# A change to a kernel

A Trainium2 kernel in raw Bass. Each change is traced through the code before it is run; then its result is given, and at the end why.

## The inputs

From the reference program:

~~~python
kernel_name = 'mk_adj_resnorm_d4_adj_r2_ac0af1'
~~~

The reference program's inputs, by name, type and shape:

~~~text
x: float32 [16, 512, 256]
adj: float32 [512, 512]
L0_gnn_weight: float32 [256, 256]
L0_gnn_bias: float32 [256]
L1_gnn_w_qkv: float32 [256, 768]
L1_gnn_w_proj: float32 [256, 256]
L1_gnn_b_proj: float32 [256]
L1_gnn_ln_gamma: float32 [256]
L1_gnn_ln_beta: float32 [256]
L2_gnn_w3_w: float32 [256, 512]
L2_gnn_w3_b: float32 [256]
L2_gnn_u3_w: float32 [256, 256]
L2_gnn_u3_b: float32 [256]
L2_gnn_w4_w: float32 [256, 512]
L2_gnn_w4_b: float32 [256]
L2_gnn_w5_w: float32 [256, 512]
L2_gnn_w5_b: float32 [256]
L2_gnn_u5_w: float32 [256, 256]
L2_gnn_u5_b: float32 [256]
L3_gnn_Wq: float32 [256, 256]
L3_gnn_bq: float32 [256]
L3_gnn_Wk: float32 [256, 256]
L3_gnn_bk: float32 [256]
L3_gnn_Wv: float32 [256, 256]
L3_gnn_bv: float32 [256]
L3_gnn_Wo: float32 [256, 256]
L3_gnn_bo: float32 [256]
~~~

## The kernel

This version passes the check below. Parts that the changes do not touch are left out, as marked.

~~~python
from contextlib import ExitStack
import concourse.bass as bass
from concourse import mybir
F32 = mybir.dt.float32
F32R = mybir.dt.float32r
BF16 = mybir.dt.bfloat16
ALU = mybir.AluOpType
ACT = mybir.ActivationFunctionType
AX_X = mybir.AxisListType.X
P = 128
BANKS = 8
STREAMS = 2
LN_EPS = 1e-5
MASKED = 3e38
FAR = 1e9
GRU_STEPS = 3
LEAD = 3
P_RING = 4
SPARE = 32
HI, LO = 0, 1
class Signal:
    def __init__(self, sem, steps):
        self.sem, self.steps, self.next = sem, list(steps), 0
    def at(self, step, it):
        return it * len(self.steps) + self.steps.index(step) + 1
    def raised_by(self, instruction, step):
        assert self.steps[self.next] == step, (self.sem, self.steps[self.next], step)
        self.next = (self.next + 1) % len(self.steps)
        instruction.then_inc(self.sem, 1)
def attention_step(layer, t, tiles, per_group):
    step = [("attend", layer, "scores", t + LEAD)] if t + LEAD < tiles else []
    step.append(("attend", layer, "transpose", t))
    if t % per_group == 2 and t >= per_group:
        step.append(("attend", layer, "values", t // per_group - 1))
    if t == tiles - 1:
        step.append(("attend", layer, "values", t // per_group))
    return step
def weave(steps, chain):
    out, n = [], 0
    for unit, follow in chain:
        if unit:
            out.append(unit)
        for step in steps[n:n + follow]:
            out += step
        n += follow
    for step in steps[n:]:
        out += step
    return out
def adj_resnorm_kernel(nc, x, adj, w0, b0, wqkv, wproj, bproj, gamma, beta, w3, w3b, u3, u3b, w4, w4b,
                       w5, w5b, u5, u5b, wq, bq, wk, bk, wv, bv, wo, bo, out):
    B, N, D = x.shape
    H = 8
    HD = D // H
    NT = N // P
    FT = D // P
    HG = P // HD
    G = H // HG
    HALVES = 2
    QH = N // HALVES
    QT = QH // P
    PASSES = B // STREAMS
    SCALE = float(HD) ** -0.5
    GROUP = HG * QT
    GROUPS = G * HALVES
    TILES = GROUPS * GROUP
    ALL = STREAMS * TILES
    js = range(STREAMS)
    def head(j):
        return [(("scale", j), 0), (("ax", j), 1), (("w0", j), 3), (("norm0", j), 2), (("x1T", j), 2),
                (("qkv", 1, j), 0)]
    def gated(j):
        chain = [(("proj1", j), 2), (("norm_o", j), 2), (("norm1", j), 2), (("x2T", j), 1)]
        for s in range(GRU_STEPS):
            chain += [(("adj_h", s, j), 0), (("gates", s, j), 1), (("update", s, j), 1), (("blend", s, 0, j), 1),
                      (("blend", s, 1, j), 1), (("hT", s, j), 1)]
        return chain + [(None, 1), (("norm2", j), 2), (("x3T", j), 1), (("qkv", 3, j), 0)]
    steps = {n: [attention_step(n, t, ALL, GROUP) for t in range(ALL)] for n in (1, 3)}
    ahead = {n: [("attend", n, "scores", t) for t in range(LEAD)] for n in (1, 3)}
    SCHEDULE = [unit for unit, _ in head(0)] + ahead[1]
    SCHEDULE += weave(steps[1][:TILES], head(1))
    SCHEDULE += weave(steps[1][TILES:], [(None, 3)] + gated(0))
    SCHEDULE += ahead[3]
    SCHEDULE += weave(steps[3][:TILES], gated(1))
    SCHEDULE += weave(steps[3][TILES:], [(None, 3), (("proj3", 0), 3), (("norm3", 0), 0)])
    SCHEDULE += [("proj3", 1), ("norm3", 1)]
    on_bank = [[] for _ in range(BANKS)]
    bank_of, is_open, at = {}, set(), 0
    def take(*name):
        nonlocal at
        while at in is_open:
            at = (at + 1) % BANKS
        on_bank[at].append(name)
        bank_of[name] = at
        at = (at + 1) % BANKS
    for unit in SCHEDULE:
        kind, j = unit[0], unit[-1]
        if kind in ("ax", "x1T", "x2T", "x3T", "w0", "proj1", "proj3"):
# ... lines 98 to 103 left out
        elif kind in ("adj_h", "hT"):
# ... lines 105 to 112 left out
    col, at = {}, 0
# ... lines 114 to 116 left out
    WC = at
    PLAIN = col["w3"]
    x_v = x.rearrange("b (t p) d -> b p t d", p=P)
    out_v = out.rearrange("b (t p) d -> b p t d", p=P)
    with ExitStack() as ctx:
        def sb(name, shape, dt=F32):
            return ctx.enter_context(nc.sbuf_tensor(name, shape, dt))
        def sem(name):
            return ctx.enter_context(nc.semaphore(name))
        bank = [ctx.enter_context(nc.psum_tensor(f"bank{i}", [P, 512], F32)) for i in range(BANKS)]
        W = sb("W", [P, 2, FT, WC], F32R)
        adjT = sb("adjT", [P, 2, NT, N], F32R)
        mask1 = sb("mask1", [P, NT, N], BF16)
        mask3 = sb("mask3", [P, NT, N])
        rows = sb("rows", [P, 6, D])
        cols = sb("cols", [P, 7, FT])
        ident = sb("ident", [P, P])
        dinv = sb("dinv", [P, 3, NT])
        power = sb("power", [P, NT])
        eps = sb("eps", [P, NT])
        ones = sb("ones", [P, QT * HG])
        spare = sb("spare", [P, SPARE])
        res = [sb(f"res{j}", [P, NT, D]) for j in js]
        vh = [sb(f"vh{j}", [P, NT * D]) for j in js]
        feat = [sb(f"feat{j}", [P, 2, FT, N], F32R) for j in js]
        qn = [sb(f"qn{j}", [P, 2, 2 * N], F32R) for j in js]
        ka = [sb(f"ka{j}", [P, 2, FT, N], F32R) for j in js]
        stats = [sb(f"stats{j}", [P, NT, 6]) for j in js]
        mv = [sb(f"mv{j}", [P, NT, 2]) for j in js]
        rstd = [sb(f"rstd{j}", [P, NT]) for j in js]
        gate_z32 = sb("gate_z32", [P, FT, N])
        gate_t32 = sb("gate_t32", [P, FT, N])
        PT = sb("PT", [P, 2 * HG * NT * QH])
        probs = sb("probs", [P, P_RING, N])
        least = sb("least", [P, P_RING])
        sums = sb("sums", [P, 2, QT * HG])
        recip = sb("recip", [P, 2, QT * HG])
        rsum = sb("rsum", [P, QT, HG * HD])
        o32 = sb("o32", [P, 2, QH])
        pt_v = PT[:, :].rearrange("p (b h k q) -> p b h k q", b=2, h=HG, k=NT)
        v_v = [vh[j][:, :].rearrange("p (t d) -> p t d", t=NT) for j in js]
        h_v = [vh[j][:, :].rearrange("p (f n) -> p f n", f=FT) for j in js]
        nat = [qn[j][:, :, :].rearrange("p s (t d) -> p s t d", t=NT) for j in js]
        q_v = [qn[j][:, :, :].rearrange("p s (g n) -> p s g n", g=G) for j in js]
        tz, tr, hv = [gate_z32] * STREAMS, [gate_t32] * STREAMS, [gate_t32] * STREAMS
        raw = PT[:, 0:FT * PLAIN].rearrange("p (k c) -> p k c", k=FT)
        raw_w = [PT[:, FT * PLAIN + i * FT * 2 * D:FT * PLAIN + (i + 1) * FT * 2 * D]
                 .rearrange("p (o c) -> p o c", o=FT) for i in range(3)]
        raw_u = [res[1][:, 0:FT, :], res[1][:, FT:2 * FT, :]]
        adj_n = probs
        def wide(r, n):
            return rows[:, r:r + 1, :].broadcast_to([P, n, D])
        full = [sem(f"bank{i}_full") for i in range(BANKS)]
        x_loaded = [sem(f"x_loaded{j}") for j in js]
        stored = [sem(f"stored{j}") for j in js]
        raw_loaded = sem("raw_loaded")
# ... lines 173 to 192 left out
        pairs = [f"{n}{tp}" for n in norms for tp in range(NT // 2)]
        def signals(name, steps):
            return [Signal(sem(f"{name}{j}"), steps) for j in js]
        nat_hi = signals("nat_hi", nat_steps)
# ... lines 197 to 201 left out
        qk_lo = signals("qk_lo", qk_steps[1] + a_steps + qk_steps[3])
# ... lines 203 to 216 left out
        groups_all = [f"{n}.{g}" for n in (1, 3) for g in range(STREAMS * GROUPS)]
        summed = signals("summed", [f"{n}{t}" for n in ("n0", "n1", "n2", "n3") for t in range(NT)])
        shifted = Signal(sem("shifted"), tiles_all)
        exped = Signal(sem("exped"), tiles_all)
        pt_act = Signal(sem("pt_act"), [f"{n}.{t}" for n in (1, 3) for t in range(0, STREAMS * TILES, 2)])
        pt_dve = Signal(sem("pt_dve"), [f"{n}.{t}" for n in (1, 3) for t in range(1, STREAMS * TILES, 2)])
        recip_ready = Signal(sem("recip_ready"), groups_all)
        rsum_ready = Signal(sem("rsum_ready"), groups_all)
        rb_ready = Signal(sem("rb_ready"), groups_all)
        o32_ready = Signal(sem("o32_ready"), groups_all)
        def last_read(kind, *at):
            if kind in ("ax", "x1T", "x2T", "x3T"):
                return feat_lo[at[0]], f"{kind[:2]}{at[1]}"
# ... lines 230 to 249 left out
        def place(*name):
            return bank[bank_of[name]]
        def wait_free(pe, it, *name):
            uses = on_bank[bank_of[name]]
            n = uses.index(name)
            if n:
                sig, step = last_read(*uses[n - 1])
                pe.wait_ge(sig.sem, sig.at(step, it))
        def fill(instruction, *name):
            instruction.then_inc(full[bank_of[name]], 1)
        def wait_full(eng, it, *name):
            uses = on_bank[bank_of[name]]
            eng.wait_ge(full[bank_of[name]], it * len(uses) + uses.index(name) + 1)
        def tile_of(t):
            j, r = divmod(t, TILES)
            gh, r = divmod(r, GROUP)
            h, q = divmod(r, QT)
            return j, gh // HALVES, gh % HALVES, h, q
        block = ctx.enter_context(nc.Block())
        RAW_LOADS = 16 * (1 + 3 + 2 + 7 + 6 + 7)
        PREP_SPLIT = 18
        PREP_DVE = PREP_SPLIT + NT + 5
        DVE_MARKS = STREAMS * (5 * NT + NT + NT // 2 + GRU_STEPS * 2 * FT)
        @block.sync
        def _(sp):
            def raw_load(dst, src, **how):
                sp.dma_start(dst, src, **how).then_inc(raw_loaded, 16)
            raw_load(adj_n[:, :, :], adj.rearrange("(t p) m -> p t m", p=P))
            for i, w in enumerate((w3, w4, w5)):
                raw_load(raw_w[i], w.rearrange("(o p) c -> p o c", p=P))
            for i, w in enumerate((u3, u5)):
                raw_load(raw_u[i], w.rearrange("(o p) c -> p o c", p=P))
            for name, w in (("w0", w0), ("q1", wqkv), ("o1", wproj), ("q3", wq), ("k3", wk), ("v3", wv), ("o3", wo)):
                c = col[name]
                raw_load(raw[:, :, c:c + w.shape[1]], w.rearrange("(k p) c -> p k c", p=P))
            for i, b in enumerate((b0, bproj, gamma, beta, bv, bo)):
                raw_load(rows[:, i, :], b.partition_broadcast(P))
            for i, b in enumerate((bq, bk, w3b, u3b, w4b, w5b, u5b)):
                raw_load(cols[:, i, :], b.rearrange("(f p) -> p f", p=P),
                         allow_slow_non_contiguous=True)
            sp.wait_ge(prep_dve, PREP_DVE)
            def load(j, it):
                sp.dma_start(res[j][:, :, :], x_v[it * STREAMS + j]).then_inc(x_loaded[j], 16)
            def store(j, it):
                sp.wait_ge(norm_ready[j].sem, norm_ready[j].at(f"n3{NT - 1}", it))
                sp.dma_start(out_v[it * STREAMS + j], res[j][:, :, :]).then_inc(stored[j], 16)
            for j in js:
                load(j, 0)
            with sp.Fori(1, PASSES) as it:
                for j in js:
                    store(j, it - 1)
                    sp.wait_ge(stored[j], it * 16)
                    load(j, it)
            for j in js:
                store(j, PASSES - 1)
            for j in js:
                sp.wait_ge(stored[j], PASSES * 16)
        @block.gpsimd
        def _(pool):
            pool.memset(ident[:, :], 0.0).then_inc(prep_pool, 1)
            pool.memset(power[:, :], -0.5).then_inc(prep_pool, 1)
            pool.memset(eps[:, :], LN_EPS).then_inc(prep_pool, 1)
            pool.memset(ones[:, :], 1.0).then_inc(prep_pool, 1)
            pool.wait_ge(prep_pool, 4)
            pool.affine_select(out=ident[:, :], in_=ident[:, :], compare_op=ALU.not_equal, fill=1.0, base=0,
                               pattern=[[-1, P]], channel_multiplier=1).then_inc(prep_pool, 1)
            pool.wait_ge(prep_dve, 3)
            pool.tensor_tensor(dinv[:, 2, :], dinv[:, 1, :], power[:, :], ALU.pow).then_inc(prep_pool, 1)
            def rstds(j, tag, it):
                for tp in range(NT // 2):
                    step = f"{tag}{tp}"
                    sl = slice(2 * tp, 2 * tp + 2)
                    pool.wait_ge(var_ready[j].sem, var_ready[j].at(step, it))
                    i = pool.tensor_tensor(rstd[j][:, sl], mv[j][:, sl, 1], eps[:, sl], ALU.add)
                    var_eps[j].raised_by(i, step)
                    pool.wait_ge(var_eps[j].sem, var_eps[j].at(step, it))
                    i = pool.tensor_tensor(rstd[j][:, sl], rstd[j][:, sl], power[:, sl], ALU.pow)
                    rstd_ready[j].raised_by(i, step)
            def scale(j, it):
                pool.wait_ge(nat_lo[j].sem, nat_lo[j].at(f"x{NT - 1}", it))
                i = pool.tensor_tensor(res[j][:, :, :], res[j][:, :, :], wide(0, NT), ALU.add)
                biased[j].raised_by(i, "b0")
            def qkv(layer, j, it):
                pool.wait_ge(feat_lo[j].sem, feat_lo[j].at(f"x{layer}{FT - 1}", it))
                i = pool.tensor_tensor(res[j][:, :, :], res[j][:, :, :], wide(3 if layer == 1 else 5, NT), ALU.add)
                biased[j].raised_by(i, "beta" if layer == 1 else "bo")
            def proj1(j, it):
                rstds(j, "no", it)
                rstds(j, "n1", it)
            def gates(s, j, it):
                for f in range(FT):
                    pool.wait_ge(feat_hi[j].sem, feat_hi[j].at(f"r{s}{f}", it))
                    i = pool.tensor_tensor(feat[j][:, LO, f, :], tr[j][:, f, :],
                                           feat[j][:, HI, f, :].bitcast(F32), ALU.subtract)
                    gru_lo[j].raised_by(i, f"r{s}{f}")
            def hT(s, j, it):
                if s < GRU_STEPS - 1:
                    for f in range(FT):
                        pool.wait_ge(feat_hi[j].sem, feat_hi[j].at(f"h{s}{f}", it))
                        i = pool.tensor_tensor(feat[j][:, LO, f, :], h_v[j][:, f, :],
                                               feat[j][:, HI, f, :].bitcast(F32), ALU.subtract)
# ... lines 351 to 353 left out
            def attend(layer, what, t, it):
                if what == "transpose" and t % GROUP == GROUP - 1:
                    g = t // GROUP
                    pool.wait_ge(recip_ready.sem, recip_ready.at(f"{layer}.{g}", it))
                    if g:
                        wait_full(pool, it, "values", layer, g - 1)
                    i = pool.tensor_tensor(rsum[:, :, :].rearrange("p q (h d) -> p (q h) d", h=HG),
                                           recip[:, g % 2, :].unsqueeze(2).broadcast_to([P, QT * HG, HD]),
                                           ones[:, :].unsqueeze(2).broadcast_to([P, QT * HG, HD]), ALU.mult)
                    rsum_ready.raised_by(i, f"{layer}.{g}")
# ... lines 364 to 383 left out
        def _(act):
# ... lines 385 to 389 left out
            for i, name in enumerate(("w3", "w4", "w5", "u3", "u5")):
                act.wait_ge(prep_pe, NT + i + 1)
                c = col[name]
                act.activation(W[:, HI, :, c:c + D],
                               bank[(NT + i) % BANKS][:, :].rearrange("p (k c) -> p k c", k=FT),
                               ACT.Copy).then_inc(prep_act, 1)
            act.wait_ge(prep_dve, PREP_DVE)
            def evacuate_hi(j, it, name, steps, dst, bias=0.0):
                for i in range(2):
                    wait_full(act, it, *name, i)
                    b = bias if isinstance(bias, float) else bias[:, i:i + 1]
                    k = act.activation(dst(i), place(*name, i)[:, :], ACT.Identity, bias=b)
                    sig, step = steps(i)
                    sig.raised_by(k, step)
            def featured(j, it, name, tag):
                evacuate_hi(j, it, (name, j), lambda i: (feat_hi[j], f"{tag}{i}"), lambda i: feat[j][:, HI, i, :])
            def qkv(layer, j, it):
                for kind, dst in (("q", q_v[j]), ("k", ka[j])):
                    b = 0.0 if layer == 1 else cols[:, 0 if kind == "q" else 1, :]
                    evacuate_hi(j, it, (kind, layer, j), lambda i: (qk_hi[j], f"{kind}{layer}{i}"),
                                lambda i: dst[:, HI, i, :], bias=b)
            def attend(layer, what, t, it):
                if what == "scores":
                    j, g, half, h, q = tile_of(t)
                    grp = t // GROUP
                    act.wait_ge(shifted.sem, shifted.at(f"{layer}.{t}", it))
                    p = probs[:, t % P_RING, :]
                    k = act.activation(p, p, ACT.Exp, bias=least[:, t % P_RING:t % P_RING + 1], scale=-1.0,
                                       accum_out=sums[:, grp % 2, q * HG + h:q * HG + h + 1])
                    exped.raised_by(k, f"{layer}.{t}")
                elif what == "transpose":
                    if t % 2 == 0:
                        move_pt(act, layer, t, it)
                else:
                    j, gh = divmod(t, GROUPS)
                    sl = slice(gh % HALVES * QH, (gh % HALVES + 1) * QH)
                    wait_full(act, it, "values", layer, t)
                    k = act.activation(o32[:, t % 2, :], place("values", layer, t)[:, QH:2 * QH], ACT.Copy)
                    rb_ready.raised_by(k, f"{layer}.{t}")
                    act.wait_ge(o32_ready.sem, o32_ready.at(f"{layer}.{t}", it))
                    k = act.activation(feat[j][:, HI, gh // HALVES, sl], o32[:, t % 2, :], ACT.Copy)
                    feat_hi[j].raised_by(k, f"o{layer}{gh}")
            def move_pt(eng, layer, t, it):
                j, g, half, h, q = tile_of(t)
                grp = t // GROUP
                wait_full(eng, it, "transpose", layer, t)
                if grp >= 2:
                    wait_full(eng, it, "values", layer, grp - 2)
                dst = pt_v[:, grp % 2, h, :, q * P:(q + 1) * P]
                src = place("transpose", layer, t)[:, :].rearrange("p (k q) -> p k q", k=NT)
                k = eng.activation(dst, src, ACT.Copy)
                pt_act.raised_by(k, f"{layer}.{t}")
            def scale(j, it):
                act.wait_ge(x_loaded[j], it * 16 + 16)
                for t in range(NT):
                    k = act.activation(nat[j][:, HI, t, :], res[j][:, t, :], ACT.Copy, scale=dinv[:, 0, t:t + 1])
                    nat_hi[j].raised_by(k, f"x{t}")
# ... lines 447 to 455 left out
            def gates(s, j, it):
                for kind, dst, c, sig in (("r", tr[j], 4, gate_r[j]), ("z", tz[j], 2, gate_z[j])):
                    for f in range(FT):
                        wait_full(act, it, f"{kind}{s}", j, f)
                        k = act.activation(dst[:, f, :], place(f"{kind}{s}", j, f)[:, :], ACT.Tanh,
                                           bias=cols[:, c, f:f + 1], scale=0.5)
                        sig.raised_by(k, f"{kind}{s}{f}")
                        if kind == "z":
                            act.wait_ge(reset[j].sem, reset[j].at(f"r{s}{f}", it))
                            k = act.activation(feat[j][:, HI, f, :], tr[j][:, f, :], ACT.Copy)
                            feat_hi[j].raised_by(k, f"r{s}{f}")
            def update(s, j, it):
                for f in range(FT):
                    wait_full(act, it, f"c{s}", j, f)
                    k = act.activation(hv[j][:, f, :], place(f"c{s}", j, f)[:, :], ACT.Tanh, bias=cols[:, 5, f:f + 1])
                    cand[j].raised_by(k, f"c{s}{f}")
            def hT(s, j, it):
                if s < GRU_STEPS - 1:
                    for tp in range(NT // 2):
# ... lines 475 to 482 left out
            with act.Fori(0, PASSES) as it:
                for unit in SCHEDULE:
                    kind, args = unit[0], unit[1:]
                    if kind == "scale":
                        scale(*args, it)
                    elif kind in ("ax", "x1T", "x3T"):
                        featured(*args, it, kind, kind[:2])
                    elif kind == "qkv":
                        qkv(*args, it)
                    elif kind == "attend":
                        attend(*args, it)
                    elif kind == "x2T":
                        x2T(*args, it)
                    elif kind == "adj_h":
                        s, j = args
                        evacuate_hi(j, it, (f"a{s}", j), lambda i: (qk_hi[j], f"a{s}{i}"), lambda i: ka[j][:, HI, i, :])
# ... lines 499 to 505 left out
        def _(dve):
            def prep(instruction):
                instruction.then_inc(prep_dve, 1)
            dve.wait_ge(raw_loaded, RAW_LOADS)
            prep(dve.tensor_reduce(out=dinv[:, 0, :], in_=adj_n[:, :, :], axis=AX_X, op=ALU.add))
            dve.wait_ge(prep_dve, 1)
# ... lines 512 to 541 left out
            def apart():
                aparts[0] = (aparts[0] + 1) % SPARE
                dve.memset(spare[:, aparts[0]:aparts[0] + 1], 0.0)
            marks, o_added = [0], {}
            def mark(instruction):
                marks[0] += 1
                instruction.then_inc(dve_mark, 1)
                return marks[0]
            def wait_mark(m, it):
                dve.wait_ge(dve_mark, it * DVE_MARKS + m)
# ... lines 552 to 562 left out
            def featured(j, it, name, tag):
                evacuate_lo(j, it, (name, j), lambda i: (feat_hi[j], feat_lo[j], f"{tag}{i}"),
                            lambda i: feat[j][:, LO, i, :], lambda i: feat[j][:, HI, i, :])
            def moments(j, it, tag, tp, src, written):
                ms = []
                for t in (2 * tp, 2 * tp + 1):
# ... lines 569 to 583 left out
            def qkv(layer, j, it):
                for kind, buf, r in (("q", q_v[j], 0), ("k", ka[j], 1)):
                    evacuate_lo(j, it, (kind, layer, j), lambda i: (qk_hi[j], qk_lo[j], f"{kind}{layer}{i}"),
                                lambda i: buf[:, LO, i, :], lambda i: buf[:, HI, i, :],
                                bias=None if layer == 1 else cols[:, r, :])
                for tp in range(NT // 2):
                    wait_full(dve, it, "v", layer, j, tp)
                    src = place("v", layer, j, tp)[:, :].rearrange("p (t d) -> p t d", t=2)
                    dst = v_v[j][:, 2 * tp:2 * tp + 2, :]
                    if layer == 1:
                        k = dve.tensor_copy(dst, src)
                    else:
                        k = dve.tensor_tensor(dst, src, wide(4, 2), ALU.add)
                    v_ready[j].raised_by(k, f"v{layer}{tp}")
            def attend(layer, what, t, it):
                if what == "scores":
                    j, g, half, h, q = tile_of(t)
                    mask = mask1 if layer == 1 else mask3
                    wait_full(dve, it, "scores", layer, t)
                    if t >= P_RING:
                        wait_full(dve, it, "transpose", layer, t - P_RING)
                    apart()
                    k = dve.tensor_tensor_reduce(
                        out=probs[:, t % P_RING, :], in0=place("scores", layer, t)[:, :],
                        in1=mask[:, half * QT + q, :], scale=1.0, scalar=3.4e38, op0=ALU.add, op1=ALU.min,
                        accum_out=least[:, t % P_RING:t % P_RING + 1])
                    shifted.raised_by(k, f"{layer}.{t}")
                elif what == "transpose":
                    j, g, half, h, q = tile_of(t)
                    grp = t // GROUP
                    if t % 2:
                        wait_full(dve, it, "transpose", layer, t)
                        if grp >= 2:
                            wait_full(dve, it, "values", layer, grp - 2)
                        k = dve.tensor_copy(pt_v[:, grp % 2, h, :, q * P:(q + 1) * P],
                                            place("transpose", layer, t)[:, :].rearrange("p (k q) -> p k q", k=NT))
                        pt_dve.raised_by(k, f"{layer}.{t}")
                    if t % GROUP == GROUP - 1:
                        dve.wait_ge(exped.sem, exped.at(f"{layer}.{t}", it))
                        k = dve.reciprocal(recip[:, grp % 2, :], sums[:, grp % 2, :])
                        recip_ready.raised_by(k, f"{layer}.{grp}")
                else:
                    j, gh = divmod(t, GROUPS)
                    sl = slice(gh % HALVES * QH, (gh % HALVES + 1) * QH)
                    dve.wait_ge(rb_ready.sem, rb_ready.at(f"{layer}.{t}", it))
                    k = dve.tensor_tensor(o32[:, t % 2, :], place("values", layer, t)[:, 0:QH], o32[:, t % 2, :],
                                          ALU.mult)
                    o32_ready.raised_by(k, f"{layer}.{t}")
                    dve.wait_ge(feat_hi[j].sem, feat_hi[j].at(f"o{layer}{gh}", it))
                    k = dve.tensor_tensor(feat[j][:, LO, gh // HALVES, sl], o32[:, t % 2, :],
                                          feat[j][:, HI, gh // HALVES, sl].bitcast(F32), ALU.subtract)
                    feat_lo[j].raised_by(k, f"o{layer}{gh}")
            def residual(j, it, name, tag, after):
                dve.wait_ge(*after)
                for tp in range(NT // 2):
                    wait_full(dve, it, name, j, tp)
                    for i, t in enumerate((2 * tp, 2 * tp + 1)):
                        k = dve.tensor_tensor(res[j][:, t, :], place(name, j, tp)[:, i * D:(i + 1) * D],
                                              res[j][:, t, :], ALU.add)
                        summed[j].raised_by(k, f"{tag}{t}")
                    moments(j, it, tag, tp, res[j], summed[j])
            def scale(j, it):
                for t in range(NT):
                    dve.wait_ge(nat_hi[j].sem, nat_hi[j].at(f"x{t}", it))
                    k = dve.scalar_tensor_tensor(nat[j][:, LO, t, :], res[j][:, t, :], dinv[:, 0, t:t + 1],
                                                 nat[j][:, HI, t, :].bitcast(F32), ALU.mult, ALU.subtract)
                    nat_lo[j].raised_by(k, f"x{t}")
            def w0_norm(j, it):
                dve.wait_ge(biased[j].sem, biased[j].at("b0", it))
                for tp in range(NT // 2):
                    wait_full(dve, it, "w0", j, tp)
                    for i, t in enumerate((2 * tp, 2 * tp + 1)):
                        k = dve.scalar_tensor_tensor(res[j][:, t, :], place("w0", j, tp)[:, i * D:(i + 1) * D],
                                                     dinv[:, 0, t:t + 1], res[j][:, t, :], ALU.mult, ALU.add)
                        summed[j].raised_by(k, f"n0{t}")
                    moments(j, it, "n0", tp, res[j], summed[j])
            def proj1(j, it):
                for tp in range(NT // 2):
                    sl = slice(2 * tp, 2 * tp + 2)
                    wait_full(dve, it, "proj1", j, tp)
                    k = dve.tensor_tensor(v_v[j][:, sl, :],
                                          place("proj1", j, tp)[:, :].rearrange("p (t d) -> p t d", t=2),
                                          wide(1, 2), ALU.add)
                    o_ready[j].raised_by(k, f"o{tp}")
                for tp in range(NT // 2):
                    moments(j, it, "no", tp, v_v[j], o_ready[j])
                dve.wait_ge(biased[j].sem, biased[j].at("beta", it))
                for tp in range(NT // 2):
                    sl = slice(2 * tp, 2 * tp + 2)
                    o_added[j, tp] = mark(dve.tensor_tensor(res[j][:, sl, :], res[j][:, sl, :], v_v[j][:, sl, :],
                                                            ALU.add))
# ... lines 675 to 688 left out
            def x2T(j, it):
                dve.wait_ge(nat_hi[j].sem, nat_hi[j].at("rows2", it))
                k = dve.tensor_tensor(nat[j][:, LO, :, :], res[j][:, :, :], nat[j][:, HI, :, :].bitcast(F32),
                                      ALU.subtract)
                nat_lo[j].raised_by(k, "rows2")
                featured(j, it, "x2T", "x2")
            def gates(s, j, it):
                for f in range(FT):
                    dve.wait_ge(gate_r[j].sem, gate_r[j].at(f"r{s}{f}", it))
                    k = dve.scalar_tensor_tensor(tr[j][:, f, :], tr[j][:, f, :], 1.0, h_v[j][:, f, :],
                                                 ALU.add, ALU.mult)
                    reset[j].raised_by(k, f"r{s}{f}")
            def blend(s, f, j, it):
                dve.wait_ge(cand[j].sem, cand[j].at(f"c{s}{f}", it))
                m = mark(dve.tensor_tensor(hv[j][:, f, :], hv[j][:, f, :], h_v[j][:, f, :], ALU.subtract))
# ... lines 704 to 709 left out
                new_h[j].raised_by(k, f"h{s}{f}")
            def hT(s, j, it):
                if s == GRU_STEPS - 1:
                    residual(j, it, f"h{s}", "n2", (norm_ready[j].sem, norm_ready[j].at(f"n1{NT - 1}", it)))
# ... lines 714 to 721 left out
            with dve.Fori(0, PASSES) as it:
                for unit in SCHEDULE:
# ... lines 724 to 726 left out
                    elif kind in ("ax", "x1T", "x3T"):
                        featured(*args, it, kind, kind[:2])
                    elif kind == "w0":
                        w0_norm(*args, it)
                    elif kind == "qkv":
                        qkv(*args, it)
                    elif kind == "attend":
                        attend(*args, it)
                    elif kind == "proj1":
                        proj1(*args, it)
                    elif kind == "norm_o":
                        norm_o(*args, it)
                    elif kind == "x2T":
# ... lines 740 to 752 left out
                        residual(j, it, "proj3", "n3", (biased[j].sem, biased[j].at("bo", it)))
# ... lines 754 to 757 left out
        def _(pe):
            pe.wait_ge(prep_pool, 5)
            pe.wait_ge(prep_dve, 11)
            for m in range(NT):
                for t in range(NT):
# ... lines 763 to 775 left out
            def product(dst, a, b, start, stop):
                pe.matmul(dst, a(HI), b(LO), start=start, stop=False)
                pe.matmul(dst, a(HI), b(HI), start=False, stop=False)
                return pe.matmul(dst, a(LO), b(HI), start=False, stop=stop)
            def wait_sig(sig, step, it):
                pe.wait_ge(sig.sem, sig.at(step, it))
            def weight(name, kt, o=None):
                c = col[name]
                if o is None:
                    return lambda s: W[:, s, kt, c:c + D]
                return lambda s: W[:, s, kt, c + o * P:c + (o + 1) * P]
# ... lines 787 to 796 left out
            def row_product(it, name, src, w, waits):
                for tp in range(NT // 2):
# ... lines 799 to 807 left out
                    fill(k, *name, tp)
            def col_product(dst, src, w, o, start, stop):
                for kt in range(FT):
                    k = product(dst, weight(w, kt, o), lambda s: src[:, s, kt, :], start and kt == 0,
                                stop and kt == FT - 1)
                return k
            def rows_to_features(j, it, name, tag):
                for f in range(FT):
                    wait_free(pe, it, name, j, f)
                    for t in range(NT):
                        if f == 0:
# ... lines 819 to 821 left out
                    fill(k, name, j, f)
            def qkv(layer, j, it):
                wait_sig(feat_lo[j], f"x{layer}{FT - 1}", it)
                for kind in "qk":
                    for g in range(G):
                        wait_free(pe, it, kind, layer, j, g)
                        fill(col_product(place(kind, layer, j, g)[:, :], feat[j], f"{kind}{layer}", g, True, True),
                             kind, layer, j, g)
                row_product(it, ("v", layer, j), feat[j], f"v{layer}", lambda tp: ())
            def attend(layer, what, t, it):
                wait_free(pe, it, what, layer, t)
                dst = place(what, layer, t)
                if what == "scores":
                    j, g, half, h, q = tile_of(t)
                    if t % TILES == 0:
                        wait_sig(qk_lo[j], f"k{layer}{G - 1}", it)
                    rs = slice(HD * h, HD * (h + 1))
                    cs = slice((half * QT + q) * P, (half * QT + q + 1) * P)
                    k = product(dst[:, :], lambda s: q_v[j][rs, s, g, cs], lambda s: ka[j][rs, s, g, :],
                                True, True)
                elif what == "transpose":
                    wait_sig(exped, f"{layer}.{t}", it)
                    for m in range(NT):
                        k = pe.transpose(dst[:, m * P:(m + 1) * P], probs[:, t % P_RING, m * P:(m + 1) * P],
                                         ident[:, :])
                else:
                    j, gh = divmod(t, GROUPS)
                    g = gh // HALVES
                    last = (t + 1) * GROUP - 1
                    if gh == 0:
                        wait_sig(v_ready[j], f"v{layer}{NT // 2 - 1}", it)
                    wait_sig(rsum_ready, f"{layer}.{t}", it)
                    for q in range(QT):
                        pe.transpose(dst[:, QH + q * P:QH + (q + 1) * P], rsum[:, q, :], ident[:, :])
                    wait_sig(pt_act, f"{layer}.{last - 1}", it)
                    wait_sig(pt_dve, f"{layer}.{last}", it)
                    for m in range(NT):
                        for h in range(HG):
                            c = (g * HG + h) * HD
                            k = pe.matmul(dst[h * HD:(h + 1) * HD, 0:QH], v_v[j][:, m, c:c + HD],
                                          pt_v[:, t % 2, h, m, :], start=(m == 0), stop=(m == NT - 1))
                fill(k, what, layer, t)
            def gates(s, j, it):
                for kind in "zr":
                    for o in range(FT):
                        wait_free(pe, it, f"{kind}{s}", j, o)
                        if kind == "z" and o == 0:
                            if s == 0:
                                wait_sig(feat_lo[j], f"x2{FT - 1}", it)
                            else:
                                wait_sig(gru_lo[j], f"h{s - 1}{FT - 1}", it)
                        col_product(place(f"{kind}{s}", j, o)[:, :], feat[j], "u3", o, True, False)
                wait_sig(qk_lo[j], f"a{s}{FT - 1}", it)
                for kind, w in (("r", "w4"), ("z", "w3")):
                    for o in range(FT):
                        fill(col_product(place(f"{kind}{s}", j, o)[:, :], ka[j], w, o, False, True),
                             f"{kind}{s}", j, o)
                for o in range(FT):
                    wait_free(pe, it, f"c{s}", j, o)
                    col_product(place(f"c{s}", j, o)[:, :], ka[j], "w5", o, True, False)
            def update(s, j, it):
                wait_sig(gru_lo[j], f"r{s}{FT - 1}", it)
                for o in range(FT):
                    fill(col_product(place(f"c{s}", j, o)[:, :], feat[j], "u5", o, False, True), f"c{s}", j, o)
            def hT(s, j, it):
                for tp in range(NT // 2):
                    wait_free(pe, it, f"h{s}", j, tp)
                    for f in range(FT):
                        if tp == 0:
# ... lines 891 to 925 left out
_INS = ['x', 'adj', 'L0_gnn_weight', 'L0_gnn_bias', 'L1_gnn_w_qkv', 'L1_gnn_w_proj', 'L1_gnn_b_proj',
# ... lines 927 to 929 left out
def kernel(**inputs):
# ... lines 931 to 935 left out
    arrays, args = {}, []
    for name in _INS:
        a = _np.ascontiguousarray(inputs[name])
        arrays[f"in_{name}_dram"] = a
        args.append(nc.dram_tensor(f"in_{name}_dram", a.shape, _mybir.dt.from_np(a.dtype), kind="ExternalInput").ap())
    shape = inputs["x"].shape
    args.append(nc.dram_tensor("out_dram", shape, _mybir.dt.float32, kind="ExternalOutput").ap())
# ... lines 943 to 946 left out
~~~

## The check

Each version is built for the chip and then run in the instruction-level simulator with its race detector on. The run must end, and the outputs must be finite and agree with the reference within bounds. A version can fail by a data race, a semaphore race, a deadlock, NaN or inf, wrong values, a read of memory that it has not written, or a refusal by the build. The simulator fills memory that was never written with NaN and refuses most reads of bytes that still belong to an earlier tile.

## Change 1, to the kernel above

~~~diff
--- before.py
+++ after.py
@@ -15,7 +15,9 @@
 FAR = 1e9
 GRU_STEPS = 3
 LEAD = 3
-P_RING = 4
+STACK_LEAD = 3
+P_RING = 3
+PT_RING = 6
 SPARE = 32
 HI, LO = 0, 1
 class Signal:
@@ -27,8 +29,14 @@
         assert self.steps[self.next] == step, (self.sem, self.steps[self.next], step)
         self.next = (self.next + 1) % len(self.steps)
         instruction.then_inc(self.sem, 1)
-def attention_step(layer, t, tiles, per_group):
+def attention_step(layer, t, tiles, per_group, per_head):
     step = [("attend", layer, "scores", t + LEAD)] if t + LEAD < tiles else []
+    ahead = t + LEAD + STACK_LEAD
+    if ahead % per_head == 0:
+        if ahead < tiles:
+            step.append(("stack", layer, ahead // per_head))
+        elif layer == 1:
+            step.append(("stack", 3, (ahead - tiles) // per_head))
     step.append(("attend", layer, "transpose", t))
     if t % per_group == 2 and t >= per_group:
         step.append(("attend", layer, "values", t // per_group - 1))
@@ -74,15 +82,16 @@
             chain += [(("adj_h", s, j), 0), (("gates", s, j), 1), (("update", s, j), 1), (("blend", s, 0, j), 1),
                       (("blend", s, 1, j), 1), (("hT", s, j), 1)]
         return chain + [(None, 1), (("norm2", j), 2), (("x3T", j), 1), (("qkv", 3, j), 0)]
-    steps = {n: [attention_step(n, t, ALL, GROUP) for t in range(ALL)] for n in (1, 3)}
+    steps = {n: [attention_step(n, t, ALL, GROUP, QT) for t in range(ALL)] for n in (1, 3)}
     ahead = {n: [("attend", n, "scores", t) for t in range(LEAD)] for n in (1, 3)}
-    SCHEDULE = [unit for unit, _ in head(0)] + ahead[1]
+    first_heads = [("stack", 1, r) for r in range((LEAD + STACK_LEAD) // QT)]
+    SCHEDULE = [unit for unit, _ in head(0)] + first_heads + ahead[1]
     SCHEDULE += weave(steps[1][:TILES], head(1))
     SCHEDULE += weave(steps[1][TILES:], [(None, 3)] + gated(0))
     SCHEDULE += ahead[3]
     SCHEDULE += weave(steps[3][:TILES], gated(1))
-    SCHEDULE += weave(steps[3][TILES:], [(None, 3), (("proj3", 0), 3), (("norm3", 0), 0)])
-    SCHEDULE += [("proj3", 1), ("norm3", 1)]
+    SCHEDULE += weave(steps[3][TILES:], [(None, 3), (("proj3", 0), 3), (("norm3", 0), 6), (("store", 0), 4), (("load", 0), 0)])
+    SCHEDULE += [("proj3", 1), ("norm3", 1), ("store", 1), ("load", 1)]
     on_bank = [[] for _ in range(BANKS)]
     bank_of, is_open, at = {}, set(), 0
     def take(*name):
@@ -128,8 +137,8 @@
         adjT = sb("adjT", [P, 2, NT, N], F32R)
         mask1 = sb("mask1", [P, NT, N], BF16)
         mask3 = sb("mask3", [P, NT, N])
-        rows = sb("rows", [P, 6, D])
-        cols = sb("cols", [P, 7, FT])
+        rows = sb("rows", [P, 5, D])
+        cols = sb("cols", [P, 8, FT])
         ident = sb("ident", [P, P])
         dinv = sb("dinv", [P, 3, NT])
         power = sb("power", [P, NT])
@@ -137,7 +146,7 @@
         ones = sb("ones", [P, QT * HG])
         spare = sb("spare", [P, SPARE])
         res = [sb(f"res{j}", [P, NT, D]) for j in js]
-        vh = [sb(f"vh{j}", [P, NT * D]) for j in js]
+        vh = sb("vh", [P, STREAMS, NT * D])
         feat = [sb(f"feat{j}", [P, 2, FT, N], F32R) for j in js]
         qn = [sb(f"qn{j}", [P, 2, 2 * N], F32R) for j in js]
         ka = [sb(f"ka{j}", [P, 2, FT, N], F32R) for j in js]
@@ -146,24 +155,26 @@
         rstd = [sb(f"rstd{j}", [P, NT]) for j in js]
         gate_z32 = sb("gate_z32", [P, FT, N])
         gate_t32 = sb("gate_t32", [P, FT, N])
-        PT = sb("PT", [P, 2 * HG * NT * QH])
+        PT = sb("PT", [P, PT_RING * NT * QH])
+        q_stack = sb("q_stack", [P, HG, QH], F32R)
+        k_stack = sb("k_stack", [P, HG, N], F32R)
         probs = sb("probs", [P, P_RING, N])
         least = sb("least", [P, P_RING])
         sums = sb("sums", [P, 2, QT * HG])
         recip = sb("recip", [P, 2, QT * HG])
         rsum = sb("rsum", [P, QT, HG * HD])
         o32 = sb("o32", [P, 2, QH])
-        pt_v = PT[:, :].rearrange("p (b h k q) -> p b h k q", b=2, h=HG, k=NT)
-        v_v = [vh[j][:, :].rearrange("p (t d) -> p t d", t=NT) for j in js]
-        h_v = [vh[j][:, :].rearrange("p (f n) -> p f n", f=FT) for j in js]
+        pt_v = PT[:, :].rearrange("p (r k q) -> p r k q", r=PT_RING, k=NT)
+        v_v = [vh[:, j, :].rearrange("p (t d) -> p t d", t=NT) for j in js]
+        h_v = [vh[:, j, :].rearrange("p (f n) -> p f n", f=FT) for j in js]
+        STACK = 3 * HD
         nat = [qn[j][:, :, :].rearrange("p s (t d) -> p s t d", t=NT) for j in js]
         q_v = [qn[j][:, :, :].rearrange("p s (g n) -> p s g n", g=G) for j in js]
         tz, tr, hv = [gate_z32] * STREAMS, [gate_t32] * STREAMS, [gate_t32] * STREAMS
         raw = PT[:, 0:FT * PLAIN].rearrange("p (k c) -> p k c", k=FT)
-        raw_w = [PT[:, FT * PLAIN + i * FT * 2 * D:FT * PLAIN + (i + 1) * FT * 2 * D]
-                 .rearrange("p (o c) -> p o c", o=FT) for i in range(3)]
+        raw_w = [gate_z32, gate_t32, res[0][:, :, :].rearrange("p (o t) d -> p o (t d)", o=FT)]
         raw_u = [res[1][:, 0:FT, :], res[1][:, FT:2 * FT, :]]
-        adj_n = probs
+        adj_n = vh[:, :, :].rearrange("p j (h m) -> p (j h) m", m=N)
         def wide(r, n):
             return rows[:, r:r + 1, :].broadcast_to([P, n, D])
         full = [sem(f"bank{i}_full") for i in range(BANKS)]
@@ -220,6 +231,9 @@
         exped = Signal(sem("exped"), tiles_all)
         pt_act = Signal(sem("pt_act"), [f"{n}.{t}" for n in (1, 3) for t in range(0, STREAMS * TILES, 2)])
         pt_dve = Signal(sem("pt_dve"), [f"{n}.{t}" for n in (1, 3) for t in range(1, STREAMS * TILES, 2)])
+        runs_all = [f"{n}.{r}" for n in (1, 3) for r in range(ALL // QT)]
+        stacked_act = Signal(sem("stacked_act"), runs_all)
+        stacked_dve = Signal(sem("stacked_dve"), runs_all)
         recip_ready = Signal(sem("recip_ready"), groups_all)
         rsum_ready = Signal(sem("rsum_ready"), groups_all)
         rb_ready = Signal(sem("rb_ready"), groups_all)
@@ -265,8 +279,23 @@
             gh, r = divmod(r, GROUP)
             h, q = divmod(r, QT)
             return j, gh // HALVES, gh % HALVES, h, q
+        def stack(eng, signal, parts, copy, layer, run, it):
+            j, g, half, h, _ = tile_of(run * QT)
+            eng.wait_ge(qk_lo[j].sem, qk_lo[j].at(f"k{layer}{g}", it))
+            if run >= HG:
+                wait_full(eng, it, "scores", layer, (run - HG) * QT + QT - 1)
+            elif layer == 3:
+                wait_full(eng, it, "scores", 1, ALL - (HG - run) * QT + QT - 1)
+            rows_in = slice(HD * h, HD * (h + 1))
+            for keys, i, s in parts:
+                rows_out = slice(HD * i, HD * (i + 1))
+                if not keys:
+                    k = copy(q_stack[rows_out, h, :], q_v[j][rows_in, s, g, half * QH:(half + 1) * QH].bitcast(F32))
+                elif half == 0:
+                    k = copy(k_stack[rows_out, h, :], ka[j][rows_in, s, g, :].bitcast(F32))
+            signal.raised_by(k, f"{layer}.{run}")
         block = ctx.enter_context(nc.Block())
-        RAW_LOADS = 16 * (1 + 3 + 2 + 7 + 6 + 7)
+        RAW_LOADS = 16 * (1 + 3 + 2 + 7 + 5 + 8)
         PREP_SPLIT = 18
         PREP_DVE = PREP_SPLIT + NT + 5
         DVE_MARKS = STREAMS * (5 * NT + NT + NT // 2 + GRU_STEPS * 2 * FT)
@@ -276,15 +305,15 @@
                 sp.dma_start(dst, src, **how).then_inc(raw_loaded, 16)
             raw_load(adj_n[:, :, :], adj.rearrange("(t p) m -> p t m", p=P))
             for i, w in enumerate((w3, w4, w5)):
-                raw_load(raw_w[i], w.rearrange("(o p) c -> p o c", p=P))
+                raw_load(raw_w[i][:, :, :], w.rearrange("(o p) c -> p o c", p=P))
             for i, w in enumerate((u3, u5)):
                 raw_load(raw_u[i], w.rearrange("(o p) c -> p o c", p=P))
             for name, w in (("w0", w0), ("q1", wqkv), ("o1", wproj), ("q3", wq), ("k3", wk), ("v3", wv), ("o3", wo)):
                 c = col[name]
                 raw_load(raw[:, :, c:c + w.shape[1]], w.rearrange("(k p) c -> p k c", p=P))
-            for i, b in enumerate((b0, bproj, gamma, beta, bv, bo)):
+            for i, b in enumerate((b0, bproj, gamma, beta, bo)):
                 raw_load(rows[:, i, :], b.partition_broadcast(P))
-            for i, b in enumerate((bq, bk, w3b, u3b, w4b, w5b, u5b)):
+            for i, b in enumerate((bq, bk, w3b, u3b, w4b, w5b, u5b, bv)):
                 raw_load(cols[:, i, :], b.rearrange("(f p) -> p f", p=P),
                          allow_slow_non_contiguous=True)
             sp.wait_ge(prep_dve, PREP_DVE)
@@ -293,15 +322,20 @@
             def store(j, it):
                 sp.wait_ge(norm_ready[j].sem, norm_ready[j].at(f"n3{NT - 1}", it))
                 sp.dma_start(out_v[it * STREAMS + j], res[j][:, :, :]).then_inc(stored[j], 16)
+            def one_pass(it, more):
+                for unit in SCHEDULE:
+                    kind, args = unit[0], unit[1:]
+                    if kind == "store":
+                        store(*args, it)
+                    elif kind == "load" and more:
+                        j, = args
+                        sp.wait_ge(stored[j], it * 16 + 16)
+                        load(j, it + 1)
             for j in js:
                 load(j, 0)
-            with sp.Fori(1, PASSES) as it:
-                for j in js:
-                    store(j, it - 1)
-                    sp.wait_ge(stored[j], it * 16)
-                    load(j, it)
-            for j in js:
-                store(j, PASSES - 1)
+            with sp.Fori(0, PASSES - 1) as it:
+                one_pass(it, True)
+            one_pass(PASSES - 1, False)
             for j in js:
                 sp.wait_ge(stored[j], PASSES * 16)
         @block.gpsimd
@@ -331,7 +365,7 @@
                 biased[j].raised_by(i, "b0")
             def qkv(layer, j, it):
                 pool.wait_ge(feat_lo[j].sem, feat_lo[j].at(f"x{layer}{FT - 1}", it))
-                i = pool.tensor_tensor(res[j][:, :, :], res[j][:, :, :], wide(3 if layer == 1 else 5, NT), ALU.add)
+                i = pool.tensor_tensor(res[j][:, :, :], res[j][:, :, :], wide(3 if layer == 1 else 4, NT), ALU.add)
                 biased[j].raised_by(i, "beta" if layer == 1 else "bo")
             def proj1(j, it):
                 rstds(j, "no", it)
@@ -427,15 +461,14 @@
                     k = act.activation(o32[:, t % 2, :], place("values", layer, t)[:, QH:2 * QH], ACT.Copy)
                     rb_ready.raised_by(k, f"{layer}.{t}")
                     act.wait_ge(o32_ready.sem, o32_ready.at(f"{layer}.{t}", it))
-                    k = act.activation(feat[j][:, HI, gh // HALVES, sl], o32[:, t % 2, :], ACT.Copy)
+                    k = act.activation(feat[j][:, HI, gh // HALVES, sl], o32[:, t % 2, :], ACT.Identity,
+                                       bias=0.0 if layer == 1 else cols[:, 7, gh // HALVES:gh // HALVES + 1])
                     feat_hi[j].raised_by(k, f"o{layer}{gh}")
             def move_pt(eng, layer, t, it):
                 j, g, half, h, q = tile_of(t)
                 grp = t // GROUP
                 wait_full(eng, it, "transpose", layer, t)
-                if grp >= 2:
-                    wait_full(eng, it, "values", layer, grp - 2)
-                dst = pt_v[:, grp % 2, h, :, q * P:(q + 1) * P]
+                dst = pt_v[:, t // QT % PT_RING, :, q * P:(q + 1) * P]
                 src = place("transpose", layer, t)[:, :].rearrange("p (k q) -> p k q", k=NT)
                 k = eng.activation(dst, src, ACT.Copy)
                 pt_act.raised_by(k, f"{layer}.{t}")
@@ -489,6 +522,9 @@
                         featured(*args, it, kind, kind[:2])
                     elif kind == "qkv":
                         qkv(*args, it)
+                    elif kind == "stack":
+                        stack(act, stacked_act, [(False, 0, HI), (False, 1, HI)],
+                              lambda dst, src: act.activation(dst, src, ACT.Copy), *args, it)
                     elif kind == "attend":
                         attend(*args, it)
                     elif kind == "x2T":
@@ -590,10 +626,7 @@
                     wait_full(dve, it, "v", layer, j, tp)
                     src = place("v", layer, j, tp)[:, :].rearrange("p (t d) -> p t d", t=2)
                     dst = v_v[j][:, 2 * tp:2 * tp + 2, :]
-                    if layer == 1:
-                        k = dve.tensor_copy(dst, src)
-                    else:
-                        k = dve.tensor_tensor(dst, src, wide(4, 2), ALU.add)
+                    k = dve.tensor_copy(dst, src)
                     v_ready[j].raised_by(k, f"v{layer}{tp}")
             def attend(layer, what, t, it):
                 if what == "scores":
@@ -613,9 +646,7 @@
                     grp = t // GROUP
                     if t % 2:
                         wait_full(dve, it, "transpose", layer, t)
-                        if grp >= 2:
-                            wait_full(dve, it, "values", layer, grp - 2)
-                        k = dve.tensor_copy(pt_v[:, grp % 2, h, :, q * P:(q + 1) * P],
+                        k = dve.tensor_copy(pt_v[:, t // QT % PT_RING, :, q * P:(q + 1) * P],
                                             place("transpose", layer, t)[:, :].rearrange("p (k q) -> p k q", k=NT))
                         pt_dve.raised_by(k, f"{layer}.{t}")
                     if t % GROUP == GROUP - 1:
@@ -630,8 +661,10 @@
                                           ALU.mult)
                     o32_ready.raised_by(k, f"{layer}.{t}")
                     dve.wait_ge(feat_hi[j].sem, feat_hi[j].at(f"o{layer}{gh}", it))
-                    k = dve.tensor_tensor(feat[j][:, LO, gh // HALVES, sl], o32[:, t % 2, :],
-                                          feat[j][:, HI, gh // HALVES, sl].bitcast(F32), ALU.subtract)
+                    bias = 0.0 if layer == 1 else cols[:, 7, gh // HALVES:gh // HALVES + 1]
+                    k = dve.scalar_tensor_tensor(feat[j][:, LO, gh // HALVES, sl], o32[:, t % 2, :], bias,
+                                                 feat[j][:, HI, gh // HALVES, sl].bitcast(F32),
+                                                 ALU.add, ALU.subtract)
                     feat_lo[j].raised_by(k, f"o{layer}{gh}")
             def residual(j, it, name, tag, after):
                 dve.wait_ge(*after)
@@ -730,6 +763,9 @@
                         w0_norm(*args, it)
                     elif kind == "qkv":
                         qkv(*args, it)
+                    elif kind == "stack":
+                        stack(dve, stacked_dve, [(False, 2, LO), (True, 0, HI), (True, 1, LO), (True, 2, HI)],
+                              dve.tensor_copy, *args, it)
                     elif kind == "attend":
                         attend(*args, it)
                     elif kind == "proj1":
@@ -833,12 +869,11 @@
                 dst = place(what, layer, t)
                 if what == "scores":
                     j, g, half, h, q = tile_of(t)
-                    if t % TILES == 0:
-                        wait_sig(qk_lo[j], f"k{layer}{G - 1}", it)
-                    rs = slice(HD * h, HD * (h + 1))
-                    cs = slice((half * QT + q) * P, (half * QT + q + 1) * P)
-                    k = product(dst[:, :], lambda s: q_v[j][rs, s, g, cs], lambda s: ka[j][rs, s, g, :],
-                                True, True)
+                    if q == 0:
+                        wait_sig(stacked_act, f"{layer}.{t // QT}", it)
+                        wait_sig(stacked_dve, f"{layer}.{t // QT}", it)
+                    k = pe.matmul(dst[:, :], q_stack[0:STACK, h, q * P:(q + 1) * P], k_stack[0:STACK, h, :],
+                                  start=True, stop=True)
                 elif what == "transpose":
                     wait_sig(exped, f"{layer}.{t}", it)
                     for m in range(NT):
@@ -859,7 +894,7 @@
                         for h in range(HG):
                             c = (g * HG + h) * HD
                             k = pe.matmul(dst[h * HD:(h + 1) * HD, 0:QH], v_v[j][:, m, c:c + HD],
-                                          pt_v[:, t % 2, h, m, :], start=(m == 0), stop=(m == NT - 1))
+                                          pt_v[:, (t * HG + h) % PT_RING, m, :], start=(m == 0), stop=(m == NT - 1))
                 fill(k, what, layer, t)
             def gates(s, j, it):
                 for kind in "zr":
~~~

### Trace

**1. Hunks in order.**
- Constants: `STACK_LEAD = 3`, `P_RING` 4 to 3, `PT_RING = 6`.
- `attention_step` gains `per_head` and emits `("stack", layer, run)` units. SCHEDULE gains `first_heads`, stores and loads.
- `rows` 6 to 5 and `cols` 7 to 8, with `bv` moved to column 7. `vh` becomes one tensor.
- `PT` shrinks to 6 slots. `q_stack` and `k_stack` are new. `raw_w` moves to `gate_z32`, `gate_t32` and `res[0]`, and `adj_n` moves to `vh`.
- Signals `stacked_act` and `stacked_dve`, and the helper `stack`, are new. `RAW_LOADS` changes.
- Sync engine: `one_pass` follows SCHEDULE.
- Pool: the row index of `bo` becomes 4.
- ACT and DVE: the `values` waits go from the PT moves, the `bv` bias moves to the attention output, and `stack` is dispatched.
- PE: scores become one matmul over 96 rows, and values index the PT ring.

**2. Sizes.** A bank of 512 columns is read as N and as two tiles of D, so N=512 and D=256. Then HD=32, NT=4, FT=2, HG=4, G=2, QH=256, QT=2, GROUP=8, TILES=32 and ALL=64. SBUF bytes per partition:
- W 57344 (WC=3584), adjT 16384, masks 12288, rows 5120, small constants 816: 91952.
- res 8192, vh 8192, feat 16384, qn 16384, ka 16384: 157488.
- stats, mv and rstd 288, gates 8192, PT 24576, stacks 12288, probs 6144: 208976.
- least 12, sums and recip 128, rsum 1024, o32 2048: 212188.

The Trainium skill's SBUF page gives about 208 KiB usable, which is 212992 bytes. About 800 bytes remain, and small alignment losses near 100 bytes do not consume them. It fits.

**3. Staging buffers.** `raw` needs 2*2304=4608 floats of PT's 6144. `raw_w[2]` is `[P, 2, 512]` over `res[0]`, and `adj_n` is `[P, 4, 512]` over `vh`. Could x overwrite w5 in `res[0]`? The load follows `sp.wait_ge(prep_dve, PREP_DVE)`. That count has a term of 5 for the five transposed weights, the same guard that covers `raw_u` in `res[1]`. The inner prep lines are left out. `RAW_LOADS` is 1+3+2+7+5+8 loads, matching the five rows and eight cols. Closed on the printed lines.

**4. Operand contents.** ACT writes q_stack rows 0-31 and 32-63 with HI. DVE writes q rows 64-95 with LO, and k rows HI, LO, HI. The 96-row contraction gives HI·HI + HI·LO + LO·HI, the same three products as `product`. The copies span 32 partitions and start at multiples of 32. `k_stack[h]` is filled only at `half == 0` and stays valid for half 1 of the same g, because the next write to slot h with `half == 0` is eight runs later. Values are right.

**5. Reuse of the stacks.** Run r waits for the last scores tile of run r-4. Layer 3 run 0 waits for layer 1 tile 64-8+1=57, the last tile of run 28. Does layer 1 of the next pass lack a wait? `qk_lo` at `k1{g}` follows a PE product issued after all the earlier scores, and MATMULs complete in program order on the skill's TensorE page. Closed.

**6. PT ring without the `values` wait.** Run 6 (tiles 12, 13) reuses slot 0, which group 0 read. `("attend", 1, "values", 0)` sits at t=10, and the move waits for transpose 12, later on PE. Run 10 (t=20) replaces run 4, whose values unit is at t=18. In general run 4m+2 starts at t=8m+4, after values m-1 at t=8m+2. At the layer change, values 7 is issued at t=63. PE order closes all of these.

**7. Probs ring of 3.** DVE `scores` t+3 waits for transpose t. On PE, scores t+3 and transpose t need `exped` t, which belongs to an earlier score unit. No cycle arises there.

**8. Where each stack unit falls against the `qkv` that feeds it.** `stack` begins with `eng.wait_ge(qk_lo[j].sem, qk_lo[j].at(f"k{layer}{g}", it))`. The increments come from DVE's `evacuate_lo` in its `qkv` unit, so in every engine's list `qkv` must precede the stack unit.
- Layer 1, stream 0: `head(0)` ends with `qkv`, then `first_heads` gives runs 0, 1, 2. Good.
- Layer 1, stream 1: run 16 is emitted when t+6=32, at t=26. `head(1)` has follows 0+1+3+2+2=8, so `qkv` comes after t=7. Good.
- Layer 3, stream 1: run 16 is again at t=26. `gated(1)` has follows 2+2+2+1=7, three GRU steps of 5 make 22, then 1+2+1 make 26. Its `qkv` comes after t=25, just in time.
- Layer 3, stream 0: run 0 is emitted inside layer 1's steps when t+6=64, at t=58; run 1 at t=60 and run 2 at t=62. The chain here is `[(None, 3)] + gated(0)`, with follows 3+26=29. The steps placed before `("qkv", 3, 0)` are t=32 through t=60.

**9. Is that last placement exact?** By `weave`, the offset after `(None, 3)` is 3, after `x2T` 10, after three GRU steps 25, and after `(None, 1)` 26. `("norm2", 0)` is then appended, followed by offsets 26 and 27, which are t=58 and t=59. `("x3T", 0)` follows with offset 28, t=60. Only then does `("qkv", 3, 0)` appear. So `("stack", 3, 0)` stands before `x3T` and two units groups before the `qkv` it needs.

**10. What the engines do at it=0.** `qk_lo[0]` has 4 layer-1 steps, then the adj_h steps (3 GRU steps of 2, so 6), then q30, q31, k30, k31. `at("k30", 0)` is 4+6+3=13. When DVE reaches `("stack", 3, 0)`, it has raised 10. The three increments it waits for come from its own `qkv(3, 0)`, later in its stream. VectorE is strictly in order and its wait blocks everything behind it. ACT stops at the same unit, before its own `x3T` and `qkv`. PE soon lacks its evacuations and exponentials. Could another engine raise `qk_lo`? The prefix in `pairs` of signals names DVE's lo evacuation only, through `evacuate_lo` (body left out), and any raise would in any case need PE's k3 product, which depends on `feat_lo` x3 written by DVE's `x3T`, also behind the wait. The wait cannot be met.

**11. Remaining places.** SP's store waits for n3 and its load for `stored`, with counts it*16+16, consistent. The bias through `cols[:, 7, g]` matches the feature-by-partition layout: values rows sit at h*HD in group g, and since normalised probabilities sum to one, adding bv after is the same sum. ACT and DVE both add it, so LO = (o + b) - HI is consistent. The overwrite of ka by `adj_h` follows PE fills after all stacked scores of that stream.

**12. Weighing.** No data race, wrong operand or overflow was found earlier. The self-wait at t=58 of layer 1 is certain in the first pass on any timing. The forecast is that the run stops with DVE and ACT waiting on `qk_lo0` for 13 while it stands at 10.

Verdict before the run: it deadlocks (chance of passing: 3 in 100).

### Result

The version deadlocked.

~~~text
DeadlockException: Deadlock detected!
simulate(): machine quiescent with 6 timeline(s) still parked — deadlock:
  Core 0: DVE waits for an instruction of its own.
  The program has branches, so an instruction said to be still to come may never run.
  Core 0: DVE is stuck at I-2925 (EventSemaphore, just before kernel.py:293): qk_lo0 (Sem130) is 10 and must be >= 13. DVE I-1973 (TensorTensor, kernel.py:594) adds 1 on each pass of its loop, and DVE is stuck in that loop at I-2925; 13 more instructions would add to it.
  Core 0: ACT is stuck at I-1137 (EventSemaphore, just before kernel.py:527): qk_lo0 (Sem130) is 10 and must be >= 13. DVE I-1973 (TensorTensor, kernel.py:594) adds 1 on each pass of its loop, and DVE is stuck in that loop at I-2925; 13 more instructions would add to it.
  Core 0: PE is stuck at I-5631 (EventSemaphore, just before kernel.py:813): feat_lo0 (Sem124) is 10 and must be >= 12. DVE I-1888 (TensorTensor, kernel.py:594) adds 1 on each pass of its loop, and DVE is stuck in that loop at I-2925; 15 more instructions would add to it.
  Core 0: SP is stuck at I-7247 (FusedRegOps, just before kernel.py:324): norm_ready0 (Sem142) is 12 and must be >= 16. DVE I-1953 (TensorScalarPtr, kernel.py:617) adds 1 on each pass of its loop, and DVE is stuck in that loop at I-2925; 15 more instructions would add to it.
  Core 0: PL is stuck at I-314 (TensorTensor, kernel.py:368): feat_lo0 (Sem124) is 10 and must be >= 12. DVE I-1888 (TensorTensor, kernel.py:594) adds 1 on each pass of its loop, and DVE is stuck in that loop at I-2925; 15 more instructions would add to it.
~~~

## Trying a fix

Steps 8 to 10 found this fault: DVE and ACT park at `("stack", 3, 0)` with qk_lo0 at 10 of 13, ahead of DVE's own `("qkv", 3, 0)`. The layer 3 lead runs must follow that unit; moving `gated(0)` earlier would put `proj1` before values 3.

~~~diff
--- before.py
+++ after.py
@@ -36,6 +36,4 @@
         if ahead < tiles:
             step.append(("stack", layer, ahead // per_head))
-        elif layer == 1:
-            step.append(("stack", 3, (ahead - tiles) // per_head))
     step.append(("attend", layer, "transpose", t))
     if t % per_group == 2 and t >= per_group:
@@ -85,9 +83,9 @@
     steps = {n: [attention_step(n, t, ALL, GROUP, QT) for t in range(ALL)] for n in (1, 3)}
     ahead = {n: [("attend", n, "scores", t) for t in range(LEAD)] for n in (1, 3)}
-    first_heads = [("stack", 1, r) for r in range((LEAD + STACK_LEAD) // QT)]
-    SCHEDULE = [unit for unit, _ in head(0)] + first_heads + ahead[1]
+    first_heads = {n: [("stack", n, r) for r in range((LEAD + STACK_LEAD) // QT)] for n in (1, 3)}
+    SCHEDULE = [unit for unit, _ in head(0)] + first_heads[1] + ahead[1]
     SCHEDULE += weave(steps[1][:TILES], head(1))
     SCHEDULE += weave(steps[1][TILES:], [(None, 3)] + gated(0))
-    SCHEDULE += ahead[3]
+    SCHEDULE += first_heads[3] + ahead[3]
     SCHEDULE += weave(steps[3][:TILES], gated(1))
     SCHEDULE += weave(steps[3][TILES:], [(None, 3), (("proj3", 0), 3), (("norm3", 0), 6), (("store", 0), 4), (("load", 0), 0)])
~~~

Layer 3 runs 0, 1 and 2 now follow `qkv(3, 0)` and precede scores 0 to 2; run 3 comes at t=0, so the order of `runs_all` holds. They wait for layer 1 scores 57, 59 and 61, all issued earlier. Run 16 of layer 3 still follows `qkv(3, 1)` at t=26. No count or space changes. What remains is a fault in the unreached layer 3 path or the pass boundary, which the deadlock could hide; that seems less likely than a pass. Chance of passing: 85 in 100.

The patched version passed the check.

The run confirms the cure for the order and that the fault hid no second one within this check; a chip was not tried. Layer 3 runs 0 to 2 no longer stand among layer 1's last attention steps; of their old places only that of run 2, at t=62, stood after `("qkv", 3, 0)`. They now stand directly before the first scores, as in layer 1. Runs from 3 on keep their place. `("stack", 3, 16)` at t=26 still follows `("qkv", 3, 1)` with no step to spare.

## Why change 1 failed

In the list of an in-order engine, a wait has to stand after every instruction of that engine that the awaited increment needs. On DVE that is the raise of `qk_lo` itself, in its `qkv` unit. The rule comes from the code: VectorE works through SCHEDULE in order. Before the change there were no stack units, and the first layer 3 scores came in `ahead[3]`, after the weave.

A chip would hang too (not run): the Trainium skill's hang page names unsatisfiable semaphore waits as a cause.

The trace in hindsight. The forecast was right. Steps 8 to 10 decided it, and their counts recount.

Step 10 is false in "The prefix in `pairs` of signals names DVE's lo evacuation only": `pairs` lists norm steps, while `qk_lo` is built by `signals("qk_lo", ...)`. Step 7 is false in "scores t+3 and transpose t need `exped` t": only the transpose has that printed wait; scores wait for the stacked signals and `wait_free`.

Step 3 rests partly on left-out prep lines, and step 10 on `evacuate_lo`. The message confirms that DVE adds to `qk_lo0`. The patched version keeps the rings, stacks and buffers, so its pass bears out the conclusions of steps 2 to 7 for the simulator.

To carry over. When a change adds a prefetch unit to a static schedule shared by in-order engines, count the interleaving to check that the unit comes after the unit that raises its semaphore, for every layer and stream, above all where one layer's steps prefetch for the next.
